# A change to a kernel

A Trainium2 kernel in raw Bass. Each change is traced through the code before it is run; then its result is given, and at the end why.

## The reference

~~~python
import numpy as np
import jax
import jax.numpy as jnp
def _softmax(x, axis=-1):
    return jax.nn.softmax(x, axis=axis)
def _gelu(x):
    return jax.nn.gelu(x, approximate=True)
def _silu(x):
    return jax.nn.silu(x)
def _sigmoid(x):
    return jax.nn.sigmoid(x)
def _layernorm(x, axis=-1, eps=1e-05):
    m = jnp.mean(x, axis=axis, keepdims=True)
    v = jnp.var(x, axis=axis, keepdims=True)
    return (x - m) / jnp.sqrt(v + eps)
def _scatter_add(tgt, idx, src, axis=0):
    return tgt.at[idx].add(src)
def _segment_sum(src, seg, n):
    return jax.ops.segment_sum(src, seg, n)
kernel_name = 'mk_prb_d1_jaxref_r8_114a4e'
def setup_inputs(seed: int=0):
    np.random.seed(seed)
    _w = jnp.asarray
    def _L0_attn_setup():
        import jax, jax.numpy as jnp
        import numpy as np
        N_HEADS = 16
        HEAD_DIM = 128
        ROPE_BASE = 10000.0
        def _apply_rope(x, start_pos):
            B, T, H, Dh = x.shape
            half = Dh // 2
            inv_freq = 1.0 / ROPE_BASE ** (jnp.arange(0, Dh, 2, dtype=jnp.float32) / Dh)
            pos = jnp.arange(T, dtype=jnp.float32) + start_pos
            ang = pos[:, None] * inv_freq[None, :]
            cos = jnp.cos(ang)[None, :, None, :].astype(x.dtype)
            sin = jnp.sin(ang)[None, :, None, :].astype(x.dtype)
            x1 = x[..., 0::2]
            x2 = x[..., 1::2]
            r1 = x1 * cos - x2 * sin
            r2 = x1 * sin + x2 * cos
            return jnp.stack([r1, r2], axis=-1).reshape(B, T, H, Dh)
        key = jax.random.key(seed)
        k0, k1, k2, k3, k4 = jax.random.split(key, 5)
        B, T, D = (2, 256, 256)
        d_lat = 128
        x = jax.random.normal(k0, (B, T, D), dtype=jnp.float32)
        wq = jax.random.normal(k1, (D, N_HEADS * HEAD_DIM), dtype=jnp.float32) / np.sqrt(D)
        w_down = jax.random.normal(k2, (D, d_lat), dtype=jnp.float32) / np.sqrt(D)
        w_up = jax.random.normal(k3, (d_lat, 2 * N_HEADS * HEAD_DIM), dtype=jnp.float32) / np.sqrt(d_lat)
        wo = jax.random.normal(k4, (N_HEADS * HEAD_DIM, D), dtype=jnp.float32) / np.sqrt(N_HEADS * HEAD_DIM)
        return {'x': x, 'wq': wq, 'w_down': w_down, 'w_up': w_up, 'wo': wo}
    _L0_attn_in = _L0_attn_setup()
    def _L0_ffn_setup():
        import jax, jax.numpy as jnp
        import numpy as np
        B, S, D = (2, 256, 256)
        E, H, TOP_K = (8, 176, 2)
        SH = 176
        ROUTED_SCALE = 2.5
        key = jax.random.key(seed)
        ks = jax.random.split(key, 8)
        std = 0.02
        return {'x': jax.random.normal(ks[0], (B, S, D), jnp.float32), 'gate_w': jax.random.normal(ks[1], (E, D), jnp.float32) * std, 'w1': jax.random.normal(ks[2], (E, D, H), jnp.float32) * std, 'w3': jax.random.normal(ks[3], (E, D, H), jnp.float32) * std, 'w2': jax.random.normal(ks[4], (E, H, D), jnp.float32) * std, 'sw1': jax.random.normal(ks[5], (D, SH), jnp.float32) * std, 'sw3': jax.random.normal(ks[6], (D, SH), jnp.float32) * std, 'sw2': jax.random.normal(ks[7], (SH, D), jnp.float32) * std}
    _L0_ffn_in = _L0_ffn_setup()
    _d = {'L0_attn_x': _L0_attn_in['x'], 'L0_attn_wq': _L0_attn_in['wq'], 'L0_attn_w_down': _L0_attn_in['w_down'], 'L0_attn_w_up': _L0_attn_in['w_up'], 'L0_attn_wo': _L0_attn_in['wo'], 'L0_ffn_gate_w': _L0_ffn_in['gate_w'], 'L0_ffn_w1': _L0_ffn_in['w1'], 'L0_ffn_w2': _L0_ffn_in['w2'], 'L0_ffn_w3': _L0_ffn_in['w3'], 'L0_ffn_sw1': _L0_ffn_in['sw1'], 'L0_ffn_sw2': _L0_ffn_in['sw2'], 'L0_ffn_sw3': _L0_ffn_in['sw3']}
    _x0 = _d['L0_attn_x']
    _d['L0_attn_x'] = jax.random.normal(jax.random.fold_in(jax.random.key(seed), 1), (4, 512, 256), dtype=_x0.dtype)
    del _x0
    return _d
def reference(L0_attn_x, L0_attn_wq, L0_attn_w_down, L0_attn_w_up, L0_attn_wo, L0_ffn_gate_w, L0_ffn_w1, L0_ffn_w2, L0_ffn_w3, L0_ffn_sw1, L0_ffn_sw2, L0_ffn_sw3):
    def _L0_attn_ref(x, wq, w_down, w_up, wo):
        import jax, jax.numpy as jnp
        import numpy as np
        N_HEADS = 16
        HEAD_DIM = 128
        ROPE_BASE = 10000.0
        def _apply_rope(x, start_pos):
            B, T, H, Dh = x.shape
            half = Dh // 2
            inv_freq = 1.0 / ROPE_BASE ** (jnp.arange(0, Dh, 2, dtype=jnp.float32) / Dh)
            pos = jnp.arange(T, dtype=jnp.float32) + start_pos
            ang = pos[:, None] * inv_freq[None, :]
            cos = jnp.cos(ang)[None, :, None, :].astype(x.dtype)
            sin = jnp.sin(ang)[None, :, None, :].astype(x.dtype)
            x1 = x[..., 0::2]
            x2 = x[..., 1::2]
            r1 = x1 * cos - x2 * sin
            r2 = x1 * sin + x2 * cos
            return jnp.stack([r1, r2], axis=-1).reshape(B, T, H, Dh)
        B, T, D = x.shape
        H, Dh = (N_HEADS, HEAD_DIM)
        scale = Dh ** (-0.5)
        q = (x @ wq).reshape(B, T, H, Dh)
        c_kv = x @ w_down
        kv_up = (c_kv @ w_up).reshape(B, T, H, 2 * Dh)
        k, v = (kv_up[..., :Dh], kv_up[..., Dh:])
        q = _apply_rope(q, 0)
        k = _apply_rope(k, 0)
        scores = jnp.einsum('bqhd,bkhd->bhqk', q, k) * scale
        causal = jnp.tril(jnp.ones((T, T), dtype=bool))
        scores = jnp.where(causal[None, None, :, :], scores, jnp.float32(-jnp.inf))
        attn = jax.nn.softmax(scores, axis=-1)
        out = jnp.einsum('bhqk,bkhd->bqhd', attn, v).reshape(B, T, H * Dh)
        return out @ wo
    def _L0_ffn_ref(x, gate_w, w1, w2, w3, sw1, sw2, sw3):
        import jax, jax.numpy as jnp
        import numpy as np
        B, S, D = (2, 256, 256)
        E, H, TOP_K = (8, 176, 2)
        SH = 176
        ROUTED_SCALE = 2.5
        b, s, d = x.shape
        xt = x.reshape(b * s, d)
        scores = jax.nn.sigmoid(xt @ gate_w.T)
        top_scores, top_idx = jax.lax.top_k(scores, TOP_K)
        top_scores = top_scores / (jnp.sum(top_scores, axis=-1, keepdims=True) + 1e-20)
        top_scores = top_scores * ROUTED_SCALE
        combine = jnp.sum(jax.nn.one_hot(top_idx, E, dtype=xt.dtype) * top_scores[..., None], axis=1)
        h = jnp.einsum('td,edh->eth', xt, w1)
        u = jnp.einsum('td,edh->eth', xt, w3)
        y = jnp.einsum('eth,ehd->etd', jax.nn.silu(h) * u, w2)
        routed = jnp.einsum('etd,te->td', y, combine)
        shared = jax.nn.silu(xt @ sw1) * (xt @ sw3) @ sw2
        return (routed + shared).reshape(b, s, d)
    x = L0_attn_x
    xn = _layernorm(x, axis=-1)
    x = x + _L0_attn_ref(xn, L0_attn_wq, L0_attn_w_down, L0_attn_w_up, L0_attn_wo) + _L0_ffn_ref(xn, L0_ffn_gate_w, L0_ffn_w1, L0_ffn_w2, L0_ffn_w3, L0_ffn_sw1, L0_ffn_sw2, L0_ffn_sw3)
    return x
_drawn_inputs = setup_inputs
def setup_inputs(seed=0):
    import zlib
    import numpy as np
    out = dict(_drawn_inputs(seed))
    spreads = {}
    factors = {'L0_ffn_gate_w': 11.015,
     'L0_ffn_sw1': 4.159,
     'L0_ffn_sw2': 4.117,
     'L0_ffn_sw3': 4.12,
     'L0_ffn_w1': 3.604,
     'L0_ffn_w2': 3.566,
     'L0_ffn_w3': 3.572}
    for name, (base, spread) in spreads.items():
        noise = np.random.default_rng([zlib.crc32(name.encode()), seed]).standard_normal(out[name].shape)
        drawn = base * np.exp(spread * noise) if base else spread * noise
        out[name] = jnp.asarray(drawn.astype(out[name].dtype))
    for name, factor in factors.items():
        out[name] = (out[name] * factor).astype(out[name].dtype)
    return out
~~~

## The kernel

This version passes the check below. Parts that the changes do not touch are left out, as marked.

~~~python
from contextlib import ExitStack
import concourse.bass as bass
import numpy as np
from concourse import mybir
B, T, D = 4, 512, 256
H, DH, DL = 16, 128, 128
E, HID, TOP_K = 8, 176, 2
ROUTED_SCALE = 2.5
ROPE_BASE = 10000.0
EPS = 1e-5
SCALE = DH ** -0.5
P = 128
KD = D // P
NT = T // P
TT = B * NT
# ... lines 16 to 22 left out
LEAD = 3
CPARTS = 3
# ... lines 25 to 32 left out
WQ, WK, WUV, WO = 0, 512, 768, 1024
ATTN_COLS = 1536
W1, W3, W2 = 0, 512, 1024
FFN_COLS = 1536
PT_AT = [0, 512, 896, 1152]
PR_AT = [0, 128, 384, 768]
PROBS = 1280
# ... lines 40 to 45 left out
def moe_attention_kernel(nc, x_d, attn_d, ffn_d, wdown_d, gate_d, cos_d, sin_d, mask_d, ident_d,
                         iota_d, sel_d, out_d):
    with ExitStack() as ctx:
# ... lines 49 to 52 left out
        def sem(name):
            return ctx.enter_context(nc.semaphore(name))
        acc = sb("acc", [P, TT, D])
        xn_hi = sb("xn_hi", [P, KD, B * T], F32R)
        xn_lo = sb("xn_lo", [P, KD, B * T], F32R)
        ct_hi = sb("ct_hi", [P, B * T], F32R)
        ct_lo = sb("ct_lo", [P, B * T], F32R)
        c_hi = sb("c_hi", [P, TT, DL], F32R)
        c_lo = sb("c_lo", [P, TT, DL], F32R)
        combT = sb("combT", [CPARTS * (E + 1), B * T], BF16)
        cos_t = sb("cos_t", [P, T])
        sin_t = sb("sin_t", [P, T])
        mask = sb("mask", [P, T])
        ident = sb("ident", [P, P])
        raw_a = sb("raw_a", [P, ATTN_COLS])
        raw_f = sb("raw_f", [P, FFN_COLS])
        wa_hi = sb("wa_hi", [P, 2, WUV], F32R)
# ... lines 70 to 72 left out
        wf_hi = sb("wf_hi", [P, 2, FFN_COLS], F32R)
# ... lines 74 to 79 left out
        probs = sb("probs", [P, 2, PROBS])
# ... lines 81 to 84 left out
        th = sb("th", [P, T])
        act = sb("act", [P, T])
        g_hi = sb("g_hi", [P, T], F32R)
        g_lo = sb("g_lo", [P, T], F32R)
# ... lines 89 to 91 left out
        bn = sb("bn", [P, TT, 6])
        mv = sb("mv", [P, TT, 2])
        std = sb("std", [P, TT])
        rstd = sb("rstd", [P, 3, TT])
        gate_r = sb("gate_r", [P, KD, E])
        gate = sb("gate", [P, KD, 2 * E], F32R)
        iota = sb("iota", [P, E])
        top = sb("top", [P, TT, 8])
        topi = sb("topi", [P, TT, 8], U32)
        topf = sb("topf", [P, TT, 2])
        tsum = sb("tsum", [P, 2, TT])
        topw = sb("topw", [P, TT, 2])
        partb = sb("partb", [P, TT, CPARTS * (E + 1)], BF16)
        s_bank = [ps(f"scores{i}", [P, T]) for i in range(2)]
        pt_bank = ps("probs_t", [P, T])
        u_bank = ps("u_acc", [P, T])
        qk_bank = ps("qk_proj", [P, T])
        f_bank = ps("ffn", [P, T])
# ... lines 110 to 115 stand in the diff
        xn_ok, xt_ok, xhi_ok, xlo_ok = sem("xn_ok"), sem("xt_ok"), sem("xhi_ok"), sem("xlo_ok")
        wd_hi_ok, wd_lo_ok = sem("wd_hi_ok"), sem("wd_lo_ok")
# ... lines 118 to 124 stand in the diff
        proj_ok, swap_ok, cosm_ok, sinm_ok = sem("proj_ok"), sem("swap_ok"), sem("cosm_ok"), sem("sinm_ok")
        rot_ok, rhi_ok, rlo_ok = sem("rot_ok"), sem("rhi_ok"), sem("rlo_ok")
        score_ok, max_ok, exp_ok, rsum_ok, prob_ok = (sem("score_ok"), sem("max_ok"), sem("exp_ok"),
                                                      sem("rsum_ok"), sem("prob_ok"))
        pt_ok, pthi_ok, ptlo_ok = sem("pt_ok"), sem("pthi_ok"), sem("ptlo_ok")
        u_ok, uhi_ok, ulo_ok = sem("u_ok"), sem("uhi_ok"), sem("ulo_ok")
        d_done, y_done, out_free = sem("d_done"), sem("y_done"), sem("out_free")
        h_ok, tanh_h_ok, gated_ok = sem("h_ok"), sem("tanh_h_ok"), sem("gated_ok")
# ... lines 133 to 144 stand in the diff
        def f32(ap):
            return ap.bitcast(F32)
        def need(eng, semaphore, value, fused=True):
            if isinstance(value, int):
                if value > 0:
                    eng.wait_ge(semaphore, value)
                return
# ... lines 152 to 159 stand in the diff
                    slot(it, s)
            for s in range(LOOPS * BODY, SLOTS):
                slot(0, s)
        def exists(it, m):
            return True if not isinstance(it, int) else 0 <= m < SLOTS
# ... lines 165 to 173 left out
            q, r = s // 8 + 1, s % 8
            if s < 0 or (isinstance(it, int) and q >= PAIRS):
                return None, None
            return q, r
# ... lines 178 to 194 stand in the diff
                sp.wait_ge(wa_hi_ok, p + 1)
                sp.wait_ge(wa_lo_ok, p + 1)
                sp.wait_ge(m_ok, p + 1)
                sp.dma_start(raw_a[:, :], attn_d[bass.ds(p + 1, 1)].rearrange("a p n -> p (a n)")).then_inc(ld_a, 16)
            def ffn_weights(p, parity):
                sp.wait_ge(wf_hi_ok, p + 1)
                sp.wait_ge(wf_lo_ok, p + 1)
                sp.dma_start(raw_f[:, :], ffn_d[bass.ds(p + 1, 1)].rearrange("a p n -> p (a n)")).then_inc(ld_f, 16)
                sp.wait_ge(cw_ok, 8 * p + 1)
                sp.dma_start(sel[:, parity, :], sel_d[bass.ds(p + 1, 1)].rearrange("a p n -> p (a n)")).then_inc(ld_f, 16)
            with sp.Fori(0, LOOPS) as it:
# ... lines 206 to 209 left out
            for b in range(B):
                sp.wait_ge(out_free, 1 + B * (PAIRS - 1) + b + 1)
                sp.dma_start(out_d[b].rearrange("(i p) d -> p i d", p=P),
                             acc[:, NT * b:NT * b + NT, :]).then_inc(st_out, 16)
            sp.wait_ge(st_out, 16 * B)
        @block.tensor
        def _(pe):
            def product(out, pairs, start, stop, **kw):
                n = 0
                for (a_hi, a_lo), (b_hi, b_lo) in pairs:
                    for a, b in ((a_hi, b_hi), (a_hi, b_lo), (a_lo, b_hi)):
                        last = pe.matmul(out, a, b, start=start and n == 0,
                                         stop=stop and n == 3 * len(pairs) - 1, **kw)
                        n += 1
                return last
            def value_output(parity):
                for hp in range(2):
# ... lines 227 to 232 stand in the diff
                for i in range(NT):
                    t = NT * b + i
                    pe.wait_ge(xn_ok, t + 1)
                    if b >= 2 and i == 0:
                        pe.wait_ge(xhi_ok, KD * (b - 1))
                        pe.wait_ge(xlo_ok, KD * (b - 1))
                    for k in range(KD):
                        last = pe.transpose(banks[b % 2][k][:, i * P:i * P + P],
                                            xn[:, t // 4 % 2, t % 4, k * P:k * P + P], ident[:, :])
                    last.then_inc(xt_ok, 1)
            pe.wait_ge(wd_hi_ok, 2)
            pe.wait_ge(wd_lo_ok, 2)
# ... lines 245 to 284 stand in the diff
                return [(xn_hi[:, k, b * T:b * T + T], xn_lo[:, k, b * T:b * T + T]) for k in range(KD)]
            def project(it, m, which):
                if not exists(it, m):
                    return
                par, b, hp = where(m)
                if m % 8 == 0 and which == 0:
                    need(pe, wa_hi_ok, pair_at(it, m // 8) + 1)
# ... lines 292 to 294 left out
                if which == 0:
                    c = hp * DH
                    prods = [((wa_hi[:, par, WQ + 256 * k + c:WQ + 256 * k + c + DH],
# ... lines 298 to 303 left out
                product(qk_bank[:, :], prods, True, True).then_inc(proj_ok, 1)
            def scores(it, m, i):
                if not exists(it, m):
                    return
                k = NT - 1 - i
                if k == 0:
                    need(pe, rhi_ok, at(it, 2, m + 1))
                    need(pe, rlo_ok, at(it, 2, m + 1))
                need(pe, exp_ok, at(it, 4, m) + k - 1)
                q, n = (m % 2, 0, slice(i * P, i * P + P)), (i + 1) * P
                product(s_bank[i % 2][:, 0:n],
                        [((qk_hi[:, q[0], 0, q[2]], qk_lo[:, q[0], 0, q[2]]),
                          (qk_hi[:, m % 2, 1, 0:n], qk_lo[:, m % 2, 1, 0:n]))], True, True).then_inc(score_ok, 1)
            def transposes(it, m, j):
# ... lines 318 to 322 left out
                for i in range(j, NT):
                    a = PR_AT[i] + j * P
                    last = pe.transpose(pt_bank[:, (i - j) * P:(i - j + 1) * P], probs[:, m % 2, a:a + P],
                                        ident[:, :])
                last.then_inc(pt_ok, 1)
            def weighted(it, m, j):
# ... lines 329 to 336 left out
                last = product(u_bank[:, j * P:T], [((c_hi[:, t, :], c_lo[:, t, :]),
# ... lines 338 to 340 left out
            def out_products(parts, w_hi, w_lo, opens):
                a_hi, a_lo = parts
                for i in range(NT):
                    t = slice(i * P, i * P + P)
                    last = product(out_bank[:, i, :], [((a_hi[:, t], a_lo[:, t]), (w_hi, w_lo))],
                                   opens and i % 2 == 0, False, skip_group_check=True)
                return last
            def outputs(it, s):
# ... lines 349 to 359 left out
                def d():
# ... lines 361 to 369 left out
                    last = out_products((u_hi, u_lo), m_hi[:, par, hp * D:hp * D + D],
                                        m_lo[:, par, hp * D:hp * D + D], even)
                    last.then_inc(d_done, 1)
                return y, d
            def hidden(it, m, which):
# ... lines 375 to 383 left out
                product(f_bank[:, :], [((wf_hi[:, par, c + 256 * k:c + 256 * k + P],
                                         wf_lo[:, par, c + 256 * k:c + 256 * k + P]), x_of(b)[k])
                                       for k in range(KD)], True, True).then_inc((h_ok, up_ok)[which], 1)
            def combine(it, m):
# ... lines 388 to 391 left out
                if m % 8 == 0:
                    need(pe, ld_f, pair_at(it, m // 8) * 32 + 32)
                need(pe, upm_ok, at(it, 1, f + 1))
                pe.matmul(f_bank[:, :], sel[:, par, hp * P:hp * P + P].bitcast(BF16),
                          combT[:, b * T:b * T + T], start=True, stop=True).then_inc(cw_ok, 1)
            def slot(it, s):
                y, d = outputs(it, s)
                q, r = prep(it, s)
                transposes(it, s + 1, 0)
                if r == 4:
# ... lines 402 to 409 stand in the diff
                scores(it, s + 2, 2)
                weighted(it, s + 1, 1)
                transposes(it, s + 1, 2)
                project(it, s + 3, 1)
                scores(it, s + 2, 1)
                hidden(it, s + 1, 0)
                weighted(it, s + 1, 2)
                transposes(it, s + 1, 3)
                scores(it, s + 2, 0)
                y()
                if r == 3:
                    need(pe, cosm_ok, at(it, 2, s + 4))
                    need(pe, ld_a, (pair_at(it, q) + 1) * 16)
# ... lines 423 to 467 stand in the diff
                need(ac, proj_ok, at(it, 2, m) + which + 1)
                need(ac, rot_ok, at(it, 2, m - 1) + which + 1)
                for half in range(2):
                    last = ac.activation(swapped[64 * half:64 * half + 64, which, :],
                                         qk_bank[64 - 64 * half:128 - 64 * half, :], ACT.Copy)
                last.then_inc(swap_ok, 1)
            def rot_parts(it, m, which):
# ... lines 475 to 478 left out
                ac.activation(qk_hi[:, m % 2, which, :], rot[:, which, :], ACT.Copy).then_inc(rhi_ok, 1)
# ... lines 480 to 490 left out
            def pt_parts(it, m, j):
# ... lines 492 to 497 left out
                ac.activation(pt_hi[:, PT_AT[j]:PT_AT[j] + n], pt_bank[:, 0:n], ACT.Copy).then_inc(pthi_ok, 1)
            def u_parts(it, m):
# ... lines 500 to 503 left out
                ac.activation(u_hi[:, :], u_bank[:, :], ACT.Copy).then_inc(uhi_ok, 1)
            def tanh(it, m):
# ... lines 506 to 510 left out
                ac.activation(th[:, :], f_bank[:, :], ACT.Tanh, scale=0.5).then_inc(tanh_h_ok, 1)
            def g_parts(it, m):
# ... lines 513 to 517 left out
                ac.activation(g_hi[:, :], act[:, :], ACT.Copy).then_inc(ghi_ok, 1)
            def weights(it, s):
# ... lines 520 to 522 left out
                if r == 2:
                    need(ac, d_done, at(it, 1, 8 * (q - 1) + 2))
                    need(ac, ld_a, (pair_at(it, q) + 1) * 16)
                    ac.activation(wa_hi[:, q % 2, :], raw_a[:, 0:WUV], ACT.Copy).then_inc(wa_hi_ok, 1)
                if r == 3:
                    m_parts(pair_at(it, q) + 1, q % 2)
                if r == 4 and (not isinstance(it, int) or q < FPAIRS):
                    need(ac, ld_f, (pair_at(it, q) + 1) * 32)
                    ac.activation(wf_hi[:, q % 2, :], raw_f[:, :], ACT.Copy).then_inc(wf_hi_ok, 1)
            def slot(it, s):
                u_parts(it, s)
                pt_parts(it, s + 1, 0)
                swap(it, s + 3, 0)
                g_parts(it, s)
                exps(it, s + 2, 3)
                pt_parts(it, s + 1, 1)
                rot_parts(it, s + 3, 0)
                exps(it, s + 2, 2)
                pt_parts(it, s + 1, 2)
                swap(it, s + 3, 1)
                exps(it, s + 2, 1)
                tanh(it, s + 1)
                pt_parts(it, s + 1, 3)
# ... lines 546 to 552 stand in the diff
                need(pool, wa_hi_ok, p_count_a)
                pool.tensor_tensor(wa_lo[:, parity, :], raw_a[:, 0:WUV], f32(wa_hi[:, parity, :]),
                                   ALU.subtract).then_inc(wa_lo_ok, 1)
            def ffn_parts(part_no, parity, p_count):
                need(pool, wf_hi_ok, p_count)
                c = slice(512 * part_no, 512 * part_no + 512)
# ... lines 559 to 568 stand in the diff
                need(pool, swap_ok, at(it, 2, m) + which + 1)
                pool.tensor_tensor(swapped[:, which, :], swapped[:, which, :], sin_t[:, :],
                                   ALU.mult).then_inc(sinm_ok, 1)
            def rot_parts(it, m, which):
# ... lines 573 to 575 left out
                pool.tensor_tensor(qk_lo[:, m % 2, which, :], rot[:, which, :], f32(qk_hi[:, m % 2, which, :]),
                                   ALU.subtract).then_inc(rlo_ok, 1)
            def g_parts(it, m):
# ... lines 579 to 582 left out
                pool.tensor_tensor(g_lo[:, :], act[:, :], f32(g_hi[:, :]), ALU.subtract).then_inc(glo_ok, 1)
            def weights(it, s):
# ... lines 585 to 587 left out
                if r in (4, 5, 6) and (not isinstance(it, int) or q < FPAIRS):
                    ffn_parts(r - 4, q % 2, pair_at(it, q) + 1)
            def slot(it, s):
                sin_product(it, s + 3, 0)
                g_parts(it, s)
                rot_parts(it, s + 3, 0)
# ... lines 594 to 600 stand in the diff
            def step(ins):
                steps[0] += 1
                ins.then_inc(gate_step, 1)
                ve.wait_ge(gate_step, steps[0])
# ... lines 605 to 658 stand in the diff
            ve.wait_ge(tanh_ok, 1)
            step(ve.tensor_scalar(score[:, :, 0:E], score[:, :, E:2 * E], 0.5, 0.5, ALU.mult, ALU.add))
            for t in range(TT):
                last = ve.max(top[:, t, :], score[:, t, 0:E])
            step(last)
# ... lines 664 to 689 stand in the diff
                need(ve, swap_ok, at(it, 2, m) + which + 1)
                need(ve, rlo_ok, at(it, 2, m - 1) + which + 1)
                ve.tensor_tensor(rot[:, which, :], qk_bank[:, :], cos_t[:, :], ALU.mult).then_inc(cosm_ok, 1)
            def rotate(it, m, which):
# ... lines 694 to 697 left out
                ve.tensor_tensor(rot[:, which, :], rot[:, which, :], swapped[:, which, :],
                                 ALU.add).then_inc(rot_ok, 1)
# ... lines 700 to 707 left out
            def invert_sum(it, m, i):
# ... lines 709 to 711 left out
                ve.reciprocal(rsum[:, m % 2, i:i + 1], sums[:, m % 2, i:i + 1]).then_inc(rsum_ok, 1)
            def normalise(it, m, i):
                if not exists(it, m):
                    return
                need(ve, rsum_ok, at(it, 4, m) + NT - i)
                a = probs[:, m % 2, PR_AT[i]:PR_AT[i] + (i + 1) * P]
                ve.tensor_scalar(a, a, rsum[:, m % 2, i:i + 1], None, ALU.mult).then_inc(prob_ok, 1)
            def pt_parts(it, m, j):
# ... lines 720 to 724 left out
                ve.tensor_tensor(pt_lo[:, c], pt_bank[:, 0:n], f32(pt_hi[:, c]), ALU.subtract).then_inc(ptlo_ok, 1)
            def u_parts(it, m):
# ... lines 727 to 729 left out
                ve.tensor_tensor(u_lo[:, :], u_bank[:, :], f32(u_hi[:, :]), ALU.subtract).then_inc(ulo_ok, 1)
# ... lines 731 to 738 left out
            def times_bank(it, m, filled, before, after):
# ... lines 740 to 744 left out
                ve.tensor_tensor(act[:, :], act[:, :], f_bank[:, :], ALU.mult).then_inc(after, 1)
            def add_out(it, s):
# ... lines 747 to 756 left out
                ve.tensor_tensor(a, a, out_flat, ALU.add).then_inc(out_free, 1)
            def slot(it, s):
                q, r = prep(it, s)
                times_bank(it, s, up_ok, gated_ok, upm_ok)
                u_parts(it, s)
                pt_parts(it, s + 1, 0)
                times_bank(it, s, cw_ok, upm_ok, g_ok)
                row_max(it, s + 2, 3)
                cos_product(it, s + 3, 0)
                invert_sum(it, s + 2, 3)
                pt_parts(it, s + 1, 1)
                normalise(it, s + 2, 3)
                rotate(it, s + 3, 0)
                row_max(it, s + 2, 2)
                pt_parts(it, s + 1, 2)
                invert_sum(it, s + 2, 2)
                row_max(it, s + 2, 1)
                normalise(it, s + 2, 2)
                cos_product(it, s + 3, 1)
                invert_sum(it, s + 2, 1)
                gate_h(it, s + 1)
                normalise(it, s + 2, 1)
                pt_parts(it, s + 1, 3)
# ... lines 780 to 787 stand in the diff
def _pairs_of_heads(wq, w_up, wo):
    halves = np.concatenate([np.arange(0, DH, 2), np.arange(1, DH, 2)])
    blob = np.zeros((PAIRS, P, ATTN_COLS), wq.dtype)
    q = wq.reshape(KD, P, PAIRS, 2, DH)[..., halves]
    blob[:, :, WQ:WK] = q.transpose(2, 1, 0, 3, 4).reshape(PAIRS, P, -1)
    kv = w_up.reshape(DL, PAIRS, 2, 2, DH)
    blob[:, :, WK:WUV] = kv[:, :, :, 0, :][..., halves].transpose(1, 0, 2, 3).reshape(PAIRS, P, -1)
    blob[:, :, WUV:WO] = kv[:, :, :, 1, :].transpose(1, 3, 2, 0).reshape(PAIRS, P, -1)
    blob[:, :, WO:] = wo.reshape(PAIRS, 2, DH, D).transpose(0, 2, 1, 3).reshape(PAIRS, P, -1)
    return blob
def _pairs_of_hidden(w1, w3, w2, sw1, sw3, sw2):
    n = FPAIRS * 2 * P
    up = np.zeros((2, D, n), w1.dtype)
    down = np.zeros((n, D), w1.dtype)
    for e in range(E + 1):
        at = slice(e * HID, (e + 1) * HID)
# ... lines 804 to 809 left out
def _constants():
# ... lines 811 to 814 left out
    mask = np.zeros((P, T), np.float32)
    mask[:, T - P:] = np.where(np.arange(P)[:, None] >= np.arange(P)[None, :], 0.0, -BIG)
    iota = np.tile(np.arange(E, dtype=np.float32), (P, 1))
# ... lines 818 to 824 left out
def kernel(**inputs):
# ... lines 826 to 828 left out
    ins = {
# ... lines 830 to 845 left out
~~~

## The check

Each version is built for the chip and then run in the instruction-level simulator with its race detector on. The run must end, and the outputs must be finite and agree with the reference within bounds. A version can fail by a data race, a semaphore race, a deadlock, NaN or inf, wrong values, a read of memory that it has not written, or a refusal by the build. The simulator fills memory that was never written with NaN and refuses most reads of bytes that still belong to an earlier tile.

## Change 1, to the kernel above

~~~diff
--- before.py
+++ after.py
@@ -110,6 +110,7 @@
         out_bank = ps("out_acc", [P, NT, D])
         out_flat = out_bank[:, :, :].rearrange("p i d -> p (i d)")
         ld_x, ld_const = [sem(f"ld_x{b}") for b in range(B)], sem("ld_const")
+        ld_table = sem("ld_table")
         ld_a, ld_f = sem("ld_a"), sem("ld_f")
         st_out = sem("st_out")
         stats, var_ok, std_ok, rstd_ok = sem("stats"), sem("var_ok"), sem("std_ok"), sem("rstd_ok")
@@ -118,7 +119,7 @@
         ct_ok, craw_ok, cthi_ok, ctlo_ok = sem("ct_ok"), sem("craw_ok"), sem("cthi_ok"), sem("ctlo_ok")
         c_ok, chi_ok, clo_ok = sem("c_ok"), sem("chi_ok"), sem("clo_ok")
         logit_ok, lcopy_ok, sig_ok, tanh_ok = sem("logit_ok"), sem("lcopy_ok"), sem("sig_ok"), sem("tanh_ok")
-        gate_step, part_ok, partT_ok, comb_ok = sem("gate_step"), sem("part_ok"), sem("partT_ok"), sem("comb_ok")
+        gate_step, comb_step, top_ok, part_ok, partT_ok, comb_ok = sem("gate_step"), sem("comb_step"), sem("top_ok"), sem("part_ok"), sem("partT_ok"), sem("comb_ok")
         wa_hi_ok, wa_lo_ok = sem("wa_hi_ok"), sem("wa_lo_ok")
         wf_hi_ok, wf_lo_ok = sem("wf_hi_ok"), sem("wf_lo_ok")
         m_ok, m_hi_ok, m_lo_ok = sem("m_ok"), sem("m_hi_ok"), sem("m_lo_ok")
@@ -133,12 +134,13 @@
         up_ok, upm_ok, cw_ok, g_ok = sem("up_ok"), sem("upm_ok"), sem("cw_ok"), sem("g_ok")
         ghi_ok, glo_ok = sem("ghi_ok"), sem("glo_ok")
         scores_seen = sem("scores_seen")
-        N_CONST = 7
+        N_CONST, N_TABLE = 4, 3
         wd_hi = pt_hi[:, 0:D].rearrange("p (k n) -> p k n", k=KD)
         wd_lo = pt_lo[:, 0:D].rearrange("p (k n) -> p k n", k=KD)
         wd_r = th[:, 0:D].rearrange("p (k n) -> p k n", k=KD)
         xn = probs[:, :, 0:4 * D].rearrange("p a (t d) -> p a t d", d=D)
         craw = swapped
+        ct_banks = [u_bank[:, :], out_flat[:, T:2 * T]]
         score = th[:, D:].rearrange("p (t e) -> p t e", t=TT)
         comb = probs[:, :, 4 * D:4 * D + TT * (E + 1)].rearrange("p k (t e) -> p k t e", t=TT)
         part = act[:, 0:TT * CPARTS * (E + 1)].rearrange("p (t e) -> p t e", t=TT)
@@ -152,8 +154,10 @@
             eng.wait_ge(semaphore, value)
             if not fused:
                 eng.sem_inc(scores_seen)
-        def run_slots(eng, slot):
+        def run_slots(eng, slot, before_last=None):
             for s in range(-LEAD, 0):
+                if s == -1 and before_last:
+                    before_last()
                 slot(0, s)
             with eng.Fori(0, LOOPS) as it:
                 for s in range(BODY):
@@ -178,17 +182,18 @@
         block = ctx.enter_context(nc.Block())
         @block.sync
         def _(sp):
-            sp.dma_start(ident[:, :], ident_d).then_inc(ld_const, 16)
             for b in range(B):
                 sp.dma_start(acc[:, NT * b:NT * b + NT, :],
                              x_d[b].rearrange("(i p) d -> p i d", p=P)).then_inc(ld_x[b], 16)
-            sp.dma_start(wd_r, wdown_d.rearrange("(k p) n -> p k n", p=P)).then_inc(ld_const, 16)
-            sp.dma_start(gate_r[:, :, :], gate_d.rearrange("(k p) n -> p k n", p=P)).then_inc(ld_const, 16)
-            sp.dma_start(iota[:, :], iota_d).then_inc(ld_const, 16)
+                if b == 0:
+                    sp.dma_start(ident[:, :], ident_d).then_inc(ld_const, 16)
+                    sp.dma_start(wd_r, wdown_d.rearrange("(k p) n -> p k n", p=P)).then_inc(ld_const, 16)
+                    sp.dma_start(gate_r[:, :, :], gate_d.rearrange("(k p) n -> p k n", p=P)).then_inc(ld_const, 16)
+                    sp.dma_start(iota[:, :], iota_d).then_inc(ld_const, 16)
             sp.dma_start(raw_a[:, :], attn_d[0]).then_inc(ld_a, 16)
-            sp.dma_start(cos_t[:, :], cos_d).then_inc(ld_const, 16)
-            sp.dma_start(sin_t[:, :], sin_d).then_inc(ld_const, 16)
-            sp.dma_start(mask[:, :], mask_d).then_inc(ld_const, 16)
+            sp.dma_start(cos_t[:, :], cos_d).then_inc(ld_table, 16)
+            sp.dma_start(sin_t[:, :], sin_d).then_inc(ld_table, 16)
+            sp.dma_start(mask[:, :], mask_d).then_inc(ld_table, 16)
             sp.dma_start(raw_f[:, :], ffn_d[0]).then_inc(ld_f, 16)
             sp.dma_start(sel[:, 0, :], sel_d[0]).then_inc(ld_f, 16)
             def attn_weights(p):
@@ -227,6 +232,13 @@
                     last = pe.matmul(qk_bank[:, hp * D:hp * D + D], raw_a[:, WUV + hp * DL:WUV + hp * DL + DL],
                                      raw_a[:, WO + hp * D:WO + hp * D + D], start=True, stop=True)
                 last.then_inc(m_ok, 1)
+            def latent_rows(b):
+                pe.wait_ge(craw_ok, b + 1)
+                if b:
+                    pe.wait_ge(clo_ok, b)
+                for i in range(NT):
+                    last = pe.transpose(out_flat[:, i * P:i * P + P], craw[:, b % 2, i * P:i * P + P], ident[:, :])
+                last.then_inc(c_ok, 1)
             pe.wait_ge(ld_const, 16 * N_CONST)
             banks = [s_bank, [pt_bank, qk_bank]]
             for b in range(B):
@@ -245,40 +257,37 @@
             for b in range(B):
                 pe.wait_ge(xhi_ok, KD * (b + 1))
                 pe.wait_ge(xlo_ok, KD * (b + 1))
-                pe.wait_ge(cthi_ok, b) if b else None
-                pe.wait_ge(ctlo_ok, b) if b else None
-                product(u_bank[:, :], [((wd_hi[:, k, :], wd_lo[:, k, :]),
-                                        (xn_hi[:, k, b * T:b * T + T], xn_lo[:, k, b * T:b * T + T]))
-                                       for k in range(KD)], True, True).then_inc(ct_ok, 1)
                 for i in range(NT):
                     t = NT * b + i
                     for n, (a, k) in enumerate((a, k) for a in (xn_hi, xn_lo) for k in range(KD)):
                         last = pe.matmul(f_bank[:, t * 2 * E:(t + 1) * 2 * E], a[:, k, t * P:t * P + P],
                                          gate[:, k, :], start=n == 0, stop=n == 3)
                 last.then_inc(logit_ok, 1)
-                pe.wait_ge(craw_ok, b + 1)
-                if b:
-                    pe.wait_ge(chi_ok, b)
-                    pe.wait_ge(clo_ok, b)
-                for i in range(NT):
-                    last = pe.transpose(out_flat[:, i * P:i * P + P], craw[:, b % 2, i * P:i * P + P], ident[:, :])
-                last.then_inc(c_ok, 1)
+                if b >= 2:
+                    pe.wait_ge(ctlo_ok, b - 1)
+                product(ct_banks[b % 2], [((wd_hi[:, k, :], wd_lo[:, k, :]),
+                                                 (xn_hi[:, k, b * T:b * T + T], xn_lo[:, k, b * T:b * T + T]))
+                                                for k in range(KD)], True, True).then_inc(ct_ok, 1)
+                if b >= 1:
+                    latent_rows(b - 1)
             pe.wait_ge(ld_a, 16)
             value_output(0)
-            for b in range(B):
-                pe.wait_ge(part_ok, 1)
-                if b:
-                    pe.wait_ge(comb_ok, b)
-                for i in range(NT):
-                    last = pe.transpose(out_flat[0:CPARTS * (E + 1), T + i * P:T + i * P + P],
-                                        part[:, NT * b + i, :], ident[:, :])
-                last.then_inc(partT_ok, 1)
-            pe.wait_ge(comb_ok, B)
+            latent_rows(B - 1)
             pe.wait_ge(chi_ok, B)
             pe.wait_ge(clo_ok, B)
             pe.wait_ge(ctlo_ok, B)
             pe.wait_ge(m_hi_ok, 1)
             pe.wait_ge(m_lo_ok, 1)
+            def combine_weights():
+                for b in range(B):
+                    pe.wait_ge(part_ok, 1)
+                    if b:
+                        pe.wait_ge(comb_ok, b)
+                    for i in range(NT):
+                        last = pe.transpose(out_flat[0:CPARTS * (E + 1), T + i * P:T + i * P + P],
+                                            part[:, NT * b + i, :], ident[:, :])
+                    last.then_inc(partT_ok, 1)
+                pe.wait_ge(comb_ok, B)
             def where(m):
                 return (m // 8) % 2, (m % 8) // 2, m % 2
             def x_of(b):
@@ -402,8 +411,8 @@
                     need(pe, m_hi_ok, pair_at(it, q) + 1)
                     need(pe, m_lo_ok, pair_at(it, q) + 1)
                 project(it, s + 3, 0)
+                scores(it, s + 2, 3)
                 combine(it, s)
-                scores(it, s + 2, 3)
                 weighted(it, s + 1, 0)
                 transposes(it, s + 1, 1)
                 d()
@@ -423,45 +432,53 @@
                     value_output(q % 2)
                 hidden(it, s + 1, 1)
                 weighted(it, s + 1, 3)
-            run_slots(pe, slot)
+            run_slots(pe, slot, combine_weights)
         @block.scalar
         def _(ac):
             def m_parts(p_count, parity):
                 need(ac, m_ok, p_count)
                 ac.activation(m_hi[:, parity, :], qk_bank[:, :], ACT.Copy).then_inc(m_hi_ok, 1)
+            def std_of(g):
+                ac.wait_ge(var_ok, g + 1)
+                ac.activation(std[:, 8 * g:8 * g + 8], rstd[:, 0, 8 * g:8 * g + 8], ACT.Sqrt).then_inc(std_ok, 1)
+            std_of(0)
+            std_of(1)
             ac.wait_ge(ld_const, 16 * N_CONST)
             ac.activation(wd_hi, wd_r, ACT.Copy).then_inc(wd_hi_ok, 1)
             ac.activation(gate[:, :, 0:E], gate_r[:, :, :], ACT.Copy).then_inc(wd_hi_ok, 1)
-            ac.wait_ge(var_ok, 1)
-            ac.activation(std[:, :], rstd[:, 0, :], ACT.Sqrt).then_inc(std_ok, 1)
             banks = [s_bank, [pt_bank, qk_bank]]
             for b in range(B):
                 ac.wait_ge(xt_ok, NT * (b + 1))
                 for k in range(KD):
                     ac.activation(xn_hi[:, k, b * T:b * T + T], banks[b % 2][k][:, :], ACT.Copy).then_inc(xhi_ok, 1)
+            def latent_rows(b):
+                ac.wait_ge(c_ok, b + 1)
+                ac.activation(c_hi[:, NT * b:NT * b + NT, :].rearrange("p i d -> p (i d)"),
+                              out_flat[:, 0:T], ACT.Copy).then_inc(chi_ok, 1)
             for b in range(B):
                 ac.wait_ge(ct_ok, b + 1)
                 if b >= 2:
                     ac.wait_ge(c_ok, b - 1)
-                ac.activation(craw[:, b % 2, :], u_bank[:, :], ACT.Copy).then_inc(craw_ok, 1)
-                ac.activation(ct_hi[:, b * T:b * T + T], u_bank[:, :], ACT.Copy).then_inc(cthi_ok, 1)
-                ac.wait_ge(c_ok, b + 1)
-                ac.activation(c_hi[:, NT * b:NT * b + NT, :].rearrange("p i d -> p (i d)"),
-                              out_flat[:, 0:T], ACT.Copy).then_inc(chi_ok, 1)
-            ac.wait_ge(ld_a, 16)
-            ac.activation(wa_hi[:, 0, :], raw_a[:, 0:WUV], ACT.Copy).then_inc(wa_hi_ok, 1)
-            ac.wait_ge(ld_f, 32)
-            ac.activation(wf_hi[:, 0, :], raw_f[:, :], ACT.Copy).then_inc(wf_hi_ok, 1)
-            m_parts(1, 0)
+                ac.activation(craw[:, b % 2, :], ct_banks[b % 2], ACT.Copy).then_inc(craw_ok, 1)
+                ac.activation(ct_hi[:, b * T:b * T + T], ct_banks[b % 2], ACT.Copy).then_inc(cthi_ok, 1)
+                if b >= 1:
+                    latent_rows(b - 1)
             ac.wait_ge(logit_ok, B)
             ac.activation(score[:, :, :].rearrange("p t e -> p (t e)"), f_bank[:, 0:TT * 2 * E],
                           ACT.Copy).then_inc(lcopy_ok, 1)
+            ac.wait_ge(ld_a, 16)
+            ac.activation(wa_hi[:, 0, :], raw_a[:, 0:WUV], ACT.Copy).then_inc(wa_hi_ok, 1)
+            m_parts(1, 0)
+            latent_rows(B - 1)
             ac.wait_ge(sig_ok, 1)
             ac.activation(score[:, :, E:2 * E], score[:, :, 0:E], ACT.Tanh, scale=0.5).then_inc(tanh_ok, 1)
-            for b in range(B):
-                ac.wait_ge(partT_ok, b + 1)
-                ac.activation(combT[:, b * T:b * T + T], out_flat[0:CPARTS * (E + 1), T:2 * T],
-                              ACT.Copy).then_inc(comb_ok, 1)
+            ac.wait_ge(ld_f, 32)
+            ac.activation(wf_hi[:, 0, :], raw_f[:, :], ACT.Copy).then_inc(wf_hi_ok, 1)
+            def combine_weights():
+                for b in range(B):
+                    ac.wait_ge(partT_ok, b + 1)
+                    ac.activation(combT[:, b * T:b * T + T], out_flat[0:CPARTS * (E + 1), T:2 * T],
+                                  ACT.Copy).then_inc(comb_ok, 1)
             def swap(it, m, which):
                 if not exists(it, m):
                     return
@@ -546,7 +563,7 @@
                 exps(it, s + 2, 0)
                 weights(it, s)
                 rot_parts(it, s + 3, 1)
-            run_slots(ac, slot)
+            run_slots(ac, slot, combine_weights)
         @block.gpsimd
         def _(pool):
             def parts_of(p_count_a, parity):
@@ -559,10 +576,32 @@
                 ins = pool.tensor_tensor(wf_lo[:, parity, c], raw_f[:, c], f32(wf_hi[:, parity, c]), ALU.subtract)
                 if part_no == 2:
                     ins.then_inc(wf_lo_ok, 1)
-            pool.wait_ge(ld_const, 16 * N_CONST)
+            pool.wait_ge(ld_table, 16 * N_TABLE)
             parts_of(1, 0)
-            for n in range(3):
-                ffn_parts(n, 0, 1)
+            def combine_weights():
+                steps = 0
+                def step(ins):
+                    nonlocal steps
+                    steps += 1
+                    ins.then_inc(comb_step, 1)
+                    pool.wait_ge(comb_step, steps)
+                for t in range(TT):
+                    if t == 0:
+                        pool.wait_ge(top_ok, 1)
+                    for k in range(TOP_K):
+                        last = pool.tensor_scalar(comb[:, k, t, 0:E], iota[:, :], topf[:, t, k:k + 1],
+                                                  topw[:, t, k:k + 1], ALU.is_equal, ALU.mult)
+                step(last)
+                step(pool.tensor_tensor(comb[:, 0, :, 0:E], comb[:, 0, :, 0:E], comb[:, 1, :, 0:E], ALU.add))
+                for n in range(CPARTS):
+                    c = slice(n * (E + 1), (n + 1) * (E + 1))
+                    step(pool.tensor_copy(partb[:, :, c], comb[:, 0, :, :]))
+                    step(pool.tensor_copy(part[:, :, c], partb[:, :, c]))
+                    if n < CPARTS - 1:
+                        step(pool.tensor_tensor(comb[:, 0, :, :], comb[:, 0, :, :], part[:, :, c], ALU.subtract))
+                pool.nop().then_inc(part_ok, 1)
+                for n in range(3):
+                    ffn_parts(n, 0, 1)
             def sin_product(it, m, which):
                 if not exists(it, m):
                     return
@@ -594,7 +633,7 @@
                 sin_product(it, s + 3, 1)
                 weights(it, s)
                 rot_parts(it, s + 3, 1)
-            run_slots(pool, slot)
+            run_slots(pool, slot, combine_weights)
         @block.vector
         def _(ve):
             steps = [0]
@@ -605,54 +644,70 @@
             def flat(ap):
                 return ap.rearrange("p t e -> p (t e)")
             ve.memset(comb[:, :, :, :], 0.5).then_inc(out_free, 1)
-            for b in range(B):
-                ve.wait_ge(ld_x[b], 16)
+            def variance(g):
+                for b in (2 * g, 2 * g + 1):
+                    ve.wait_ge(ld_x[b], 16)
+                    for t in range(NT * b, NT * b + NT):
+                        last = ve.bn_stats(bn[:, t, :], acc[:, t, :])
+                    last.then_inc(stats, 1)
+                    ve.wait_ge(stats, b + 1)
+                    for t in range(NT * b, NT * b + NT):
+                        last = ve.bn_aggr(mv[:, t, :], bn[:, t, :])
+                step(last)
+                ve.tensor_scalar(rstd[:, 0, 8 * g:8 * g + 8], mv[:, 8 * g:8 * g + 8, 1], EPS, None,
+                                 ALU.add).then_inc(var_ok, 1)
+            def inverse_std(g):
+                v, r, n = (rstd[:, k, 8 * g:8 * g + 8] for k in range(3))
+                ve.wait_ge(std_ok, g + 1)
+                step(ve.reciprocal(r, std[:, 8 * g:8 * g + 8]))
+                step(ve.tensor_tensor(n, v, r, ALU.mult))
+                step(ve.tensor_tensor(n, n, r, ALU.mult))
+                step(ve.tensor_scalar(n, n, -0.5, 1.5, ALU.mult, ALU.add))
+                step(ve.tensor_tensor(v, n, r, ALU.mult))
+            def normalised(b):
                 for t in range(NT * b, NT * b + NT):
-                    last = ve.bn_stats(bn[:, t, :], acc[:, t, :])
-                last.then_inc(stats, 1)
-                ve.wait_ge(stats, b + 1)
-                for t in range(NT * b, NT * b + NT):
-                    last = ve.bn_aggr(mv[:, t, :], bn[:, t, :])
-            step(last)
-            step(ve.tensor_scalar(rstd[:, 0, :], mv[:, :, 1], EPS, None, ALU.add))
-            ve.nop().then_inc(var_ok, 1)
-            ve.wait_ge(std_ok, 1)
-            step(ve.reciprocal(rstd[:, 1, :], std[:, :]))
-            step(ve.tensor_tensor(rstd[:, 2, :], rstd[:, 0, :], rstd[:, 1, :], ALU.mult))
-            step(ve.tensor_tensor(rstd[:, 2, :], rstd[:, 2, :], rstd[:, 1, :], ALU.mult))
-            step(ve.tensor_scalar(rstd[:, 2, :], rstd[:, 2, :], -0.5, 1.5, ALU.mult, ALU.add))
-            step(ve.tensor_tensor(rstd[:, 0, :], rstd[:, 2, :], rstd[:, 1, :], ALU.mult))
+                    if t >= 8:
+                        ve.wait_ge(xt_ok, t - 7)
+                    ve.tensor_scalar(xn[:, t // 4 % 2, t % 4, :], acc[:, t, :], mv[:, t, 0:1],
+                                     rstd[:, 0, t:t + 1], ALU.subtract, ALU.mult).then_inc(xn_ok, 1)
+            variance(0)
+            inverse_std(0)
+            normalised(0)
+            normalised(1)
+            variance(1)
+            inverse_std(1)
             banks = [s_bank, [pt_bank, qk_bank]]
             def x_low(b):
                 for k in range(KD):
                     ve.wait_ge(xhi_ok, KD * b + k + 1)
                     ve.tensor_tensor(xn_lo[:, k, b * T:b * T + T], banks[b % 2][k][:, :],
                                      f32(xn_hi[:, k, b * T:b * T + T]), ALU.subtract).then_inc(xlo_ok, 1)
-            for b in range(B):
-                for t in range(NT * b, NT * b + NT):
-                    if t >= 8:
-                        ve.wait_ge(xt_ok, t - 7)
-                    ve.tensor_scalar(xn[:, t // 4 % 2, t % 4, :], acc[:, t, :], mv[:, t, 0:1], rstd[:, 0, t:t + 1],
-                                     ALU.subtract, ALU.mult).then_inc(xn_ok, 1)
-                if b >= 1:
-                    x_low(b - 1)
-            x_low(B - 1)
+            x_low(0)
+            normalised(2)
+            x_low(1)
+            normalised(3)
             ve.wait_ge(wd_hi_ok, 2)
             ve.tensor_tensor(wd_lo, wd_r, f32(wd_hi), ALU.subtract).then_inc(wd_lo_ok, 1)
             ve.tensor_tensor(gate[:, :, E:2 * E], gate_r[:, :, :], f32(gate[:, :, 0:E]),
                              ALU.subtract).then_inc(wd_lo_ok, 1)
-            for b in range(B):
-                ve.wait_ge(cthi_ok, b + 1)
-                ve.tensor_tensor(ct_lo[:, b * T:b * T + T], u_bank[:, :], f32(ct_hi[:, b * T:b * T + T]),
-                                 ALU.subtract).then_inc(ctlo_ok, 1)
+            x_low(2)
+            x_low(3)
+            def latent_rows(b):
                 ve.wait_ge(chi_ok, b + 1)
                 ve.tensor_tensor(flat(c_lo[:, NT * b:NT * b + NT, :]), out_flat[:, 0:T],
                                  f32(flat(c_hi[:, NT * b:NT * b + NT, :])), ALU.subtract).then_inc(clo_ok, 1)
+            for b in range(B):
+                ve.wait_ge(cthi_ok, b + 1)
+                ve.tensor_tensor(ct_lo[:, b * T:b * T + T], ct_banks[b % 2],
+                                 f32(ct_hi[:, b * T:b * T + T]), ALU.subtract).then_inc(ctlo_ok, 1)
+                if b >= 1:
+                    latent_rows(b - 1)
             def m_parts(p_count, parity):
                 need(ve, m_hi_ok, p_count)
                 ve.tensor_tensor(m_lo[:, parity, :], qk_bank[:, :], f32(m_hi[:, parity, :]),
                                  ALU.subtract).then_inc(m_lo_ok, 1)
             m_parts(1, 0)
+            latent_rows(B - 1)
             ve.wait_ge(lcopy_ok, 1)
             ve.tensor_tensor(score[:, :, 0:E], score[:, :, 0:E], score[:, :, E:2 * E],
                              ALU.add).then_inc(sig_ok, 1)
@@ -664,26 +719,15 @@
             for t in range(TT):
                 last = ve.max_index(topi[:, t, :], top[:, t, :], score[:, t, 0:E])
             step(last)
-            step(ve.tensor_copy(topf[:, :, :], topi[:, :, 0:TOP_K]))
+            ve.tensor_copy(topf[:, :, :], topi[:, :, 0:TOP_K])
             step(ve.tensor_tensor(tsum[:, 0, :], top[:, :, 0], top[:, :, 1], ALU.add))
             step(ve.tensor_scalar(tsum[:, 0, :], tsum[:, 0, :], 1e-20, None, ALU.add))
             step(ve.reciprocal(tsum[:, 1, :], tsum[:, 0, :]))
             for k in range(TOP_K):
                 last = ve.scalar_tensor_tensor(out=topw[:, :, k], in0=top[:, :, k], scalar=0.5 * ROUTED_SCALE,
                                                in1=tsum[:, 1, :], op0=ALU.mult, op1=ALU.mult)
-            step(last)
-            for t in range(TT):
-                for k in range(TOP_K):
-                    last = ve.tensor_scalar(comb[:, k, t, 0:E], iota[:, :], topf[:, t, k:k + 1],
-                                            topw[:, t, k:k + 1], ALU.is_equal, ALU.mult)
-            step(last)
-            step(ve.tensor_tensor(comb[:, 0, :, 0:E], comb[:, 0, :, 0:E], comb[:, 1, :, 0:E], ALU.add))
-            for n in range(CPARTS):
-                c = slice(n * (E + 1), (n + 1) * (E + 1))
-                step(ve.tensor_copy(partb[:, :, c], comb[:, 0, :, :]))
-                step(ve.tensor_copy(part[:, :, c], partb[:, :, c]))
-                step(ve.tensor_tensor(comb[:, 0, :, :], comb[:, 0, :, :], part[:, :, c], ALU.subtract))
-            ve.nop().then_inc(part_ok, 1)
+            last.then_inc(top_ok, 1)
+            ve.wait_ge(ld_table, 16 * N_TABLE)
             def cos_product(it, m, which):
                 if not exists(it, m):
                     return
@@ -780,8 +824,8 @@
                 row_max(it, s + 2, 0)
                 rotate(it, s + 3, 1)
                 invert_sum(it, s + 2, 0)
+                normalise(it, s + 2, 0)
                 add_out(it, s)
-                normalise(it, s + 2, 0)
                 if r == 3:
                     m_parts(pair_at(it, q) + 1, q % 2)
             run_slots(ve, slot)
~~~

### Trace

1. Hunks in order.
   - New semaphores `ld_table`, `comb_step` and `top_ok`.
   - `N_CONST` 7 becomes 4, with `N_TABLE` 3. `ct_banks` is `u_bank` and the second bank of `out_flat`.
   - `run_slots` gains `before_last`, called before slot -1.
   - Sync: DMA order; cos, sin and mask now count on `ld_table`.
   - PE: `latent_rows`, pipelined one batch late. The combine transposes move into `combine_weights`. `scores(s+2,3)` goes before `combine`.
   - ACT: std in two groups, latent work regrouped, `combT` copies moved into `combine_weights`.
   - Pool: takes over the arithmetic on `comb`, `part` and `partb`, then `ffn_parts`.
   - DVE: variance in two groups, normalisation reordered, `comb` arithmetic removed, `normalise(s+2,0)` before `add_out`.

2. Loads. ident, wd, gate and iota give 64 on `ld_const`, and both waits ask 16*4. The three tables give 48 on `ld_table`; pool and DVE wait for 48. Pool reads `iota` with no direct wait. However, `top_ok` follows DVE's `wd_hi_ok` wait, and ACT gave that after `ld_const` 64. Ordered by that chain.

3. Variance. g=0 covers batches 0 and 1, t 0..7, and `rstd[:,0,0:8]`; g=1 covers 8..15. DVE overwrites `v` only after `std_ok`, so after ACT's read. Each small op in `inverse_std` has `step`, and `normalised` follows the last one. `normalised(2)` at t=8 waits `xt_ok` 1 and at t=11 waits 4; `normalised(3)` at t=15 waits 8. PE at b=2 wants `xlo_ok` 2, supplied by `x_low(0)` before `normalised(2)`. At b=3 it wants 4, supplied by `x_low(1)` before `normalised(3)`. No cycle.

4. Latent banks. `out_bank` is 4*256 fp32, or 4 KiB, two banks: row transposes use bank 0, odd ct products bank 1. b=0 fills `u_bank`, b=1 bank 1. b=2 waits `ctlo_ok` 1, and DVE's subtraction itself waited for `cthi_ok` 1, which follows the `craw` copy on ACT. b=3 waits `ctlo_ok` 2. PE `latent_rows(3)` waits `craw_ok` 4 and `clo_ok` 3, the latter produced by DVE's `latent_rows(2)` in its b=3 trip. `craw` slot 0 at b=2 waits `c_ok` 1. The last batch follows `value_output(0)` on PE, `m_parts` on ACT and `m_parts` on DVE, in the same order on each. Closed.

5. `topf` loses its `step`. It is followed by several DVE ops before `last.then_inc(top_ok, 1)`. VectorE's queue is strict FIFO according to the Trainium skill's PSUM page, and steps on later ops intervene, so pool's read after `top_ok` has it.

6. Which buffers does the delayed combine share with slots -3 and -2? `part` lies in `act` and `score` in `th`; gating and tanh take index s+1, so they start at slot -1, and PE's hidden product there follows PE's wait on `part_ok`. Those two close. `comb` lies in `probs[:, :, 1024:1168]` (4*256 to +16*9). That needs a look.

7. In slot -2, `scores(it, s + 2, 3)`, `exps(it, s + 2, 3)` and `normalise(it, s + 2, 3)` have m=0. `normalise` works in place on `probs[:, m % 2, PR_AT[i]:PR_AT[i] + (i + 1) * P]`, with `PR_AT[3]`=768: `probs[:,0,768:1280]`. The overlap with `comb[:,0]` is all of 1024..1168. Pieces i=0,1,2 end at 768 and miss it.

8. Does pool's combine come before or after that? It is `before_last`, so after pool's slots -3 and -2. Pool's `rot_parts(1,0)` in slot -2 consumes `rot` and `qk_hi` of m=1, and DVE issues `rotate(1,0)` after `normalise(0,3)`. Its own wait lines are left out, but the `rot`/`qk_hi` dependency puts pool's comb writes after the normalisation. This pair therefore seems ordered, not racing.

9. First consequence: the constant column. DVE sets `ve.memset(comb[:, :, :, :], 0.5)` at the start, and nothing rewrites column E=8. Pool writes only `comb[:, k, t, 0:E]`. Column 8 of `comb[:,0]` at t=0 is `probs[:,0,1032]`, and at t=15 is 1167. By slot -2 these hold normalised attention probabilities of head 0, query block 3. `pool.tensor_copy(partb[:, :, c], comb[:, 0, :, :])` takes all nine columns. The shared expert's weight is thus a probability (sums to one over up to 512 keys) or a causal zero, where 0.5 was meant. `combT` carries that into `combine` for all sixteen token tiles.

10. Second consequence: the probabilities. After the three parts, `comb[:,0]` holds a residual. PE's `transposes(it, 0, 2)` in slot -1 reads `probs[:,0,1024:1152]`, and j=3 reads 1152..1280. Both follow PE's `combine_weights`, which waits `part_ok`. So 144 of head 0's values for query block 3 are replaced by near-zero leftovers. Keys 256..399 drop out of that product.

11. Can slot -1 race on `comb[:,1]`? m=1 writes `probs[:,1,768:1280]`. ACT's `combine_weights` waits `partT_ok`, and PE issues slot -1's scores only after `part_ok`; DVE, with no `before_last`, needs those scores. Ordered after pool. `normalise(0,*)` all sit in slot -2.

12. Pool operands are all SBUF (`comb`, `iota`, `topf`, `topw`, `part`, `partb`), so no PSUM access. Each partition stays on its own core, and `comb_step` orders dependent steps. Dropping the last residual subtraction alters nothing that is read. `wf_lo` comes late, but hidden begins in slot -1 and pool does not need PE's slot -1 for it. No deadlock.

13. `scores(s+2,3)` before `combine` writes a score bank, while `combine` keeps its `upm_ok` wait before `f_bank`. `normalise` before `add_out` writes `probs`, and `add_out` reads the output bank; no wait moved between them. The bodies of `exps` and `row_max` are left out.

14. Weighing. The certain fault is the reuse of `probs[:,0,1024:1168]` after m=0's softmax is stored there. The values are finite, probabilities and small residuals, so NaN is not expected. The accesses appear chained by semaphores, so a race report is the lesser possibility. The shared expert is nearly removed from every token and head 0 is damaged. The run should end with a clear mismatch against the reference.

Verdict before the run: it gives wrong values (chance of passing: 4 in 100).

### Result

The version gave wrong values.

~~~text
output 0 (4, 512, 256): relative error 5.740e-01 (under 2e-2 is asked for); farthest at (1, 222, 179): -1.3521203994750977 for 6.35115909576416
~~~

## Trying a fix

Steps 9 and 10 already found this fault: relative error 5.740e-01, worst at (1, 222, 179), is finite, as `comb` inside `probs[:, 0]` predicts, with head 0's query block 3 there first. One repair is to give `comb` storage that is dead until slot -1, and set its constant column there.

~~~diff
--- before.py
+++ after.py
@@ -143,5 +143,5 @@
         ct_banks = [u_bank[:, :], out_flat[:, T:2 * T]]
         score = th[:, D:].rearrange("p (t e) -> p t e", t=TT)
-        comb = probs[:, :, 4 * D:4 * D + TT * (E + 1)].rearrange("p k (t e) -> p k t e", t=TT)
+        comb = probs[:, 1, 0:TOP_K * TT * (E + 1)].rearrange("p (k t e) -> p k t e", k=TOP_K, t=TT)
         part = act[:, 0:TT * CPARTS * (E + 1)].rearrange("p (t e) -> p t e", t=TT)
         def f32(ap):
@@ -589,4 +589,5 @@
                     if t == 0:
                         pool.wait_ge(top_ok, 1)
+                        pool.memset(comb[:, 0, :, E:E + 1], 0.5)
                     for k in range(TOP_K):
                         last = pool.tensor_scalar(comb[:, k, t, 0:E], iota[:, :], topf[:, t, k:k + 1],
@@ -644,5 +645,5 @@
             def flat(ap):
                 return ap.rearrange("p t e -> p (t e)")
-            ve.memset(comb[:, :, :, :], 0.5).then_inc(out_free, 1)
+            ve.nop().then_inc(out_free, 1)
             def variance(g):
                 for b in (2 * g, 2 * g + 1):
~~~

`probs[:, 1]` holds only `xn` before slot -1. `top_ok` follows `x_low(3)`, hence the last `xn` transposes; head 1's scores follow `part_ok`. All 288 values fit without new space. The pool now writes column E after `top_ok`, and `comb_step` precedes its reader. The nop keeps the `out_free` count. Left are the detector's view of the nop and memset, and some left-out use of `probs[:, 1]` or a second hidden fault; all seem less likely than a pass. Chance of passing: 84 in 100.

The patched version passed the check.

The run confirms that dead storage for `comb`, with its constant set there, is enough; the patched version was not run on a chip. This cures the fault: the delayed combine keeps its place and no wait is added. It costs pool one small memset. `th` likely offers another place, once `top_ok` shows `score` dead, with tanh's wait lines left out. The moved storage and the moved constant were not run apart.

## Why change 1 failed

The rule that decides the case is that a constant, like any other value, must survive until its last read, and scratch may be written only while the buffer under it is dead. It comes from the code. Before change 1 the shared storage was safe: DVE finished the arithmetic before `run_slots`, and PE passed `pe.wait_ge(comb_ok, B)` before any slot.

A chip running the failing order would compute the same wrong weights.

The trace in hindsight. Steps 7, 9 and 10 decided it, and their ranges recount correctly. Two side remarks are too wide. Step 9 says that nothing rewrites column 8, but pool's residual subtraction writes all nine columns, after the first copy has read them. Step 12 says that dropping the last subtraction alters nothing that is read, but the residual it leaves is what PE's transposes of step 10 read as probabilities. Neither changes the verdict. Step 8 inferred pool's order after `normalise` partly through left-out wait lines of `rot_parts`, and step 6 used left-out waits of tanh. The result, finite wrong values with no race reported, settles step 14's doubt about a race report. The damage to head 0 is gone from the patched version as well, because pool no longer writes into `probs[:, 0]`; no run measured the two kinds of damage apart. The patched version keeps the dropped `step` on `topf` and the moved `scores` and `normalise` of steps 5 and 13, and it passes.

To carry over. When a prologue computation is delayed into a pipeline's warm-up slots, list every buffer aliased by its scratch and compare the first slot that writes those columns with the scratch's last read, including constants set long before the scratch is used.
